# A change to a kernel

A Trainium2 kernel in raw Bass. Each change is traced through the code before it is run; then its result is given, and at the end why.

## The inputs

From the reference program:

~~~python
kernel_name = 'mk_xattn_seq_d2_seqx_r4_8b6be6'
~~~

The reference program's inputs, by name, type and shape:

~~~text
x: float32 [2, 512, 512]
ctx_1024: float32 [2, 1024, 256]
pos_1xS: int32 [1, 512]
mask_BxS_ik0: int32 [2, 512]
L0_xattn_ln_in_w: float32 [512]
L0_xattn_ln_post_attn_w: float32 [512]
L0_xattn_ln_post_cross_w: float32 [512]
L0_xattn_v_qkv: float32 [512, 1536]
L0_xattn_l_qkv: float32 [512, 1536]
L0_xattn_v_dense: float32 [512, 512]
L0_xattn_l_dense: float32 [512, 512]
L0_xattn_cq_w: float32 [512, 256]
L0_xattn_ckv_w: float32 [256, 512]
L0_xattn_cdense_w: float32 [256, 512]
L0_xattn_v_gate: float32 [512, 1376]
L0_xattn_v_up: float32 [512, 1376]
L0_xattn_v_down: float32 [1376, 512]
L0_xattn_l_gate: float32 [512, 1376]
L0_xattn_l_up: float32 [512, 1376]
L0_xattn_l_down: float32 [1376, 512]
L1_xattn_W_mem: float32 [512, 256]
L1_xattn_W_gate: float32 [512, 1024]
L1_xattn_b_gate: float32 [512]
L1_xattn_norm_w: float32 [512]
~~~

## The kernel

This version passes the check below. Parts that the changes do not touch are left out, as marked.

~~~python
import numpy as np
import concourse.bass as bass
from concourse import mybir
from contextlib import ExitStack
F32 = mybir.dt.float32
F32R = mybir.dt.float32r
BF16 = mybir.dt.bfloat16
I32 = mybir.dt.int32
U32 = mybir.dt.uint32
ALU = mybir.AluOpType
ACT = mybir.ActivationFunctionType
AX = mybir.AxisListType.X
P = 128
B, L, H = 2, 512, 512
T = B * L // P
TB = L // P
KH = H // P
NH = 16
HD = H // NH
C = 256
KC = C // P
CHD = C // NH
M = 1024
MT = M // P
F = 1376
EPS = 1e-6
NEG = -1e30
PAIRS = NH // 2
UNITS = B * PAIRS
SLOTS = 4
ONES = 96
FS = [384, 384, 384, 224]
NORMS = ["in", "cross", "mlp"]
TURNS = [(s, t) for s in NORMS for t in range(T)]
turn_no = {k: i for i, k in enumerate(TURNS)}
SMALL = 16 * (3 + B)
def rotary_table():
    inv = (1.0 / np.float32(10000.0) ** (np.arange(0, HD, 2, dtype=np.float32) / np.float32(HD))).astype(np.float32)
    a = np.outer(np.arange(L, dtype=np.float32), inv).astype(np.float32)
    return np.concatenate([np.cos(a), np.sin(a), -np.sin(a)], axis=1).astype(np.float32)
def raw32(ap):
    return ap.bitcast(F32)
def attention_steps(per_unit):
# ... lines 44 to 69 left out
def xattn_kernel(nc, x, ctx_in, pos, tt, ln_in_w, ln_attn_w, ln_cross_w, v_qkv, l_qkv, v_dense, l_dense,
                 cq_w, ckv_w, cdense_w, v_gate, v_up, v_down, l_gate, l_up, l_down,
                 W_mem, W_gate, b_gate, norm_w, out):
    x_d = x.rearrange("b l h -> (b l) h")
    ctx_d = ctx_in.rearrange("b m c -> (b m) c")
    out_d = out.rearrange("b l h -> (b l) h")
    table = nc.inline_tensor(rotary_table(), name="rotary_table")
    table_d = table.ap() if hasattr(table, "ap") else table
    qkv_w, dense_w = [l_qkv, v_qkv], [l_dense, v_dense]
    gate_w, up_w, down_w = [l_gate, v_gate], [l_up, v_up], [l_down, v_down]
    def scratch(name, shape, dt=F32):
        return nc.dram_tensor(name, shape, dt, kind="Internal").ap()
    q_scr = scratch("q_scr", [2, H, B * L])
    k_scr = scratch("k_scr", [2, H, B * L])
    v_scr = scratch("v_scr", [B * L, NH * 64], F32)
    cq_scr = scratch("cq_scr", [2, C, B * L])
    ck_scr = scratch("ck_scr", [2, C, B * M])
    cv_scr = scratch("cv_scr", [B * M, NH * 32], F32)
    ctxT_scr = scratch("ctxT_scr", [2, P, KC, B * M])
    ctx = ExitStack()
    with ctx:
        def sem(name):
            return ctx.enter_context(nc.semaphore(name))
        base = (nc.sbuf_base + 31) // 32 * 32
        place = [base]
        def sb_at(name, shape, dt, offset):
            return nc.alloc_sbuf_tensor_at(name, shape, dt, offset=offset)
        def keep(name, shape, dt):
            words = int(np.prod(shape[1:])) * (2 if dt == BF16 else 4)
            t = sb_at(name, shape, dt, place[0])
            place[0] += (words + 31) // 32 * 32
            return t
        def area(size):
            at = place[0]
            place[0] += size
            return at
        hs = keep("hs", [P, T, H], F32)
        actT_hi = keep("actT_hi", [P, KH, B * L], F32R)
        actT_lo = keep("actT_lo", [P, KH, B * L], F32R)
        ident = keep("ident", [P, P], F32)
# ... lines 110 to 112 left out
        w_row = keep("w_row", [P, H], F32)
        rot = keep("rot", [P, TB, 3 * HD // 2], F32)
        pos_i = keep("pos_i", [P, TB], I32)
# ... lines 116 to 131 left out
        KB = 1024
# ... lines 133 to 144 left out
        ctxT_hi = sb_at("ctxT_hi", [P, KC, B * M], F32R, base + 16 * KB)
        ctxT_lo = sb_at("ctxT_lo", [P, KC, B * M], F32R, base + 32 * KB)
# ... lines 147 to 188 left out
        def mem_at(name, shape, dt, cursor=mem):
            t = sb_at(name, shape, dt, cursor[0])
            cursor[0] += int(np.prod(shape[1:])) * 4
            return t
        mcT_hi = mem_at("mcT_hi", [P, KC, B * M], F32R)
        mcT_lo = mem_at("mcT_lo", [P, KC, B * M], F32R)
        mc_hi = mem_at("mc_hi", [P, MT, C], F32R)
        mc_lo = mem_at("mc_lo", [P, MT, C], F32R)
        mc_raw = mem_at("mc_raw", [P, MT, C], F32)
# ... lines 198 to 212 left out
        def ps(name, shape):
            return ctx.enter_context(nc.psum_tensor(name, shape, F32))
        banks = [ps("work0", [P, H]), ps("work1", [P, H]), ps("pair0", [P, 2, H]), ps("pair1", [P, 2, H]),
                 ps("acc0", [P, H]), ps("acc1", [P, H])]
        W0, W1, PR0, PR1, A0, A1 = range(6)
# ... lines 218 to 220 left out
        filled_as = {}
        def claim(pe, product, place_):
            n = fills[place_]
            fills[place_] += 1
            assert product not in filled_as, product
            filled_as[product] = (place_, n)
            if n:
                pe.wait_ge(bank_freed[place_], n)
            return banks[place_]
        def fill_done(mm, product):
            mm.then_inc(bank_filled[filled_as[product][0]], 1)
        def wait_filled(eng, product):
            place_, n = filled_as[product]
            eng.wait_ge(bank_filled[place_], n + 1)
            return banks[place_]
        def free(ins, product):
            ins.then_inc(bank_freed[filled_as[product][0]], 1)
        def wait_emptied(eng, product):
            place_, n = filled_as[product]
            eng.wait_ge(bank_freed[place_], n + 1)
        consts_ready = sem("consts_ready")
        rot_ready = sem("rot_ready")
        small_in = sem("small_in")
        masks_ready = sem("masks_ready")
        w_row_in = sem("w_row_in")
        ctx_in_s = [sem(f"ctx_in{i}") for i in range(4)]
        x_in = [sem(f"x_in{t}") for t in range(T)]
        raw_in = [sem(f"raw_in{i}") for i in range(2)]
        weights_ready = [sem(f"weights_ready{i}") for i in range(2)]
        high_copied = [sem(f"high_copied{i}") for i in range(2)]
        small_w_in = sem("small_w_in")
        small_w_ready = sem("small_w_ready")
        hi_done = sem("hi_done")
        stage_out = [sem(f"stage_out{i}") for i in range(2)]
        v_out = [sem(f"v_out{i}") for i in range(2)]
        ctxT_out = sem("ctxT_out")
        squares_done = sem("squares_done")
        rstd_done = sem("rstd_done")
        xs_done = sem("xs_done")
        by_sin_done = sem("by_sin_done")
        rotated = sem("rotated")
        stack_in = [sem(f"stack_in{i}") for i in range(SLOTS)]
# ... lines 263 to 268 left out
        stack_set = sem("stack_set")
        silu_done = sem("silu_done")
        hid_done = sem("hid_done")
        pool_chain = sem("pool_chain")
        dve_chain = sem("dve_chain")
        lmem_in = sem("lmem_in")
        mcT_in = sem("mcT_in")
        nmax_done = sem("nmax_done")
        exp_done = sem("exp_done")
        gate_in = sem("gate_in")
        gate_done = sem("gate_done")
        wm_hi_done = sem("wm_hi_done")
        wm_ready = sem("wm_ready")
        mc_in = sem("mc_in")
        mc_hi_done = sem("mc_hi_done")
        mc_ready = sem("mc_ready")
# ... lines 285 to 295 left out
        QKV = ("v", "k", "q")
        CQ_STEPS = [(b + 1) * TB + 2 for b in range(B)]
# ... lines 298 to 307 left out
        def weight_pieces(cut):
            s = cut_at[cut][0]
            if cut == "ckv":
                return [(ckv_hi[:, :, :], ckv_lo[:, :, :], ckv_raw[:, :, :])]
            if isinstance(cut, str):
                return [(qkv_hi[s][:, e, :, :], qkv_lo[s][:, e, :, :], qkv_raw[s][:, e, :, :]) for e in range(2)]
            fw = FS[cut[1]]
            a = KH * 2 * fw
            ends = [(P, 0, a // 2), (P, a // 2, a), (P, a, a + fw // P * H)]
            if fw % P:
                ends.append((fw % P, a + fw // P * H, a + (fw // P + 1) * H))
            return [(ff_hi[s][0:n, c0:c1], ff_lo[s][0:n, c0:c1], ff_raw[s][0:n, c0:c1]) for n, c0, c1 in ends]
# ... lines 320 to 328 left out
        def wait_weights(eng, cut):
            eng.wait_ge(weights_ready[cut_at[cut][0]], split_count[cut])
        self_steps = attention_steps(TB)
        cross_steps = attention_steps(MT)
        def three(pe, acc, stat, mov, first, last):
            s_hi, s_lo = stat
            m_hi, m_lo = mov
            pe.matmul(acc, s_hi, m_hi, start=first, stop=False)
            pe.matmul(acc, s_hi, m_lo, start=False, stop=False)
            return pe.matmul(acc, s_lo, m_hi, start=False, stop=last)
        def both(hi, lo, *key):
            return hi[key], lo[key]
        block = ctx.enter_context(nc.Block())
        @block.tensor
        def _(pe):
# ... lines 344 to 351 left out
            for n in range(B * M // L):
                for u in range(4 * n + 2, 4 * n + 4):
                    wait_emptied(pe, ("ctxT", u))
                for m in range(KC):
                    acc = claim(pe, ("kT", n, m), (A0, A1)[m])
# ... lines 357 to 366 left out
            def turn_act(stage, t):
                pe.wait_ge(xs_done, turn_no[(stage, t)] + 1)
                acc = claim(pe, ("actT", stage, t), t % 2)
                for k in range(KH):
                    mm = pe.transpose(acc[:, k * P:(k + 1) * P], xs[:, t % 2, k * P:(k + 1) * P], ident[:, :])
                fill_done(mm, ("actT", stage, t))
            for t in range(T):
                turn_act("in", t)
            def turn_rotated(c, t):
                pe.wait_ge(rotated, {"k": 0, "q": T}[c] + t + 1)
                acc = claim(pe, ("rotT", c, t), t % 2)
                for k in range(KH):
                    mm = pe.transpose(acc[:, k * P:(k + 1) * P], by_cos[:, t % 2, k * P:(k + 1) * P], ident[:, :])
                fill_done(mm, ("rotT", c, t))
# ... lines 381 to 397 left out
            def work_bank():
                work[0] += 1
                return work[0] % 2
# ... lines 401 to 489 left out
            for n in range(T + 3):
                if n < T:
                    wait_emptied(pe, ("self", "ctxT", n // TB, n % TB))
                    for e in range(2):
                        acc = claim(pe, ("dense", n, e), (A0, A1)[e])
# ... lines 495 to 513 left out
            for n in range(T + 2):
                if n < T:
                    wait_emptied(pe, ("cross", "ctxT", n // TB, n % TB))
                    acc = claim(pe, ("cdense", n), (A0, A1)[n % 2])
                    for k in range(KC):
# ... lines 519 to 581 left out
            for m in range(KC):
                acc = claim(pe, ("G", m), (A0, A1)[m])
                for k in range(KH):
                    mm = three(pe, acc[:, :], both(wm_hi, wm_lo, slice(None), k, slice(m * P, (m + 1) * P)),
                               both(wgT_hi, wgT_lo, slice(None), KH + k, slice(None)), k == 0, k == KH - 1)
                fill_done(mm, ("G", m))
            for b in range(B):
                for t in range((b + 1) * TB - 2, (b + 1) * TB):
                    wait_emptied(pe, ("hsT", t))
                for m in range(KC):
                    acc = claim(pe, ("qm", b, m), (PR0, PR1)[m])
                    for k in range(KH):
                        mm = three(pe, acc[:, 0, :], both(wm_hi, wm_lo, slice(None), k, slice(m * P, (m + 1) * P)),
                                   both(actT_hi, actT_lo, slice(None), k, slice(b * L, (b + 1) * L)), k == 0, k == KH - 1)
                    fill_done(mm, ("qm", b, m))
            pe.wait_ge(mcT_in, 32)
            for n in range(T + 2):
                if n < T:
                    b = n // TB
                    if n % TB == 0:
                        for m in range(KC):
                            wait_emptied(pe, ("qm", b, m))
                    acc = claim(pe, ("ms", n), (PR0, PR1)[n % 2])
                    for h in range(M // L):
                        c0 = b * M + h * L
                        for k in range(KC):
                            mm = three(pe, acc[:, h, :], both(qm_hi, qm_lo, slice(None), k, slice(n * P, (n + 1) * P)),
                                       both(mcT_hi, mcT_lo, slice(None), k, slice(c0, c0 + L)), k == 0, k == KC - 1)
                    fill_done(mm, ("ms", n))
                if n >= 2:
                    pe.wait_ge(am_done, n - 1)
                    acc = claim(pe, ("amT", n - 2), W0)
                    for k in range(KC):
                        mm = pe.transpose(acc[:, k * P:(k + 1) * P], am[:, k * P:(k + 1) * P], ident[:, :])
                    fill_done(mm, ("amT", n - 2))
                if 1 <= n <= T:
                    t = n - 1
# ... lines 619 to 641 left out
                if 1 <= n <= T:
                    t = n - 1
                    acc = claim(pe, ("gate", t), A1)
                    for k in range(KH):
                        three(pe, acc[:, :], both(actT_hi, actT_lo, slice(None), k, slice(t * P, (t + 1) * P)),
                              both(wgT_hi, wgT_lo, slice(None), k, slice(None)), k == 0, False)
                    pe.wait_ge(mc_ready, t // TB + 1)
                    acc = claim(pe, ("am", t), A0)
                    for m in range(MT):
                        if m % 4 == 0:
                            wait_emptied(pe, ("attnT", t, m // 4))
                        mm = three(pe, acc[:, 0:C], both(attnT_hi, attnT_lo, slice(None), m, slice(None)),
                                   both(mc_hi, mc_lo, slice(None), m, slice(None)), m == 0, m == MT - 1)
                    fill_done(mm, ("am", t))
        @block.scalar
        def _(act):
            def hi_part(product, dst, src_of):
                acc = wait_filled(act, product)
                hi_no[product] = len(hi_no) + 1
                act.activation(dst, src_of(acc), ACT.Copy).then_inc(hi_done, 1)
            def tiles(acc, n=KH):
                return acc[:, 0:n * P].rearrange("p (k t) -> p k t", k=n)
            def staged_hi(product, src_of=lambda a: a[:, :]):
                z = stage_no[product]
                if z >= 2:
                    act.wait_ge(stage_out[z % 2], 32 * (z // 2))
                hi_part(product, stage_hi[:, z % 2, :], src_of)
            def squares(stage, t, product):
                if product is None:
                    act.wait_ge(x_in[t], 16)
                else:
                    wait_emptied(act, product)
                before = NORMS.index(stage) * T + t
                if before:
                    act.wait_ge(squares_done, before)
                act.activation(square_out[:, :], hs[:, t, :], ACT.Square,
                               accum_out=sum_sq[:, NORMS.index(stage), t:t + 1]).then_inc(squares_done, 1)
            def act_hi(product, t, n=KH):
                hi_part(product, actT_hi[:, 0:n, t * P:(t + 1) * P], lambda a: tiles(a, n))
            def copy_high(cut, i=None):
                s = cut_at[cut][0]
                for hi, lo, raw in weight_pieces(cut)[slice(None) if i is None else slice(i, i + 1)]:
                    act.activation(hi, raw, ACT.Copy).then_inc(high_copied[s], 1)
            act.wait_ge(raw_in[1], 16)
            copy_high("ckv")
            for u in range(B * MT):
                hi_part(("ctxT", u), ctxT_hi[:, :, u * P:(u + 1) * P], lambda a: tiles(a, KC))
                if u % 2:
                    squares("in", u // 2, None)
            for n in range(B * M // L):
                for m in range(KC):
                    staged_hi(("kT", n, m))
            act.wait_ge(raw_in[0], 32)
            copy_high("v")
            act.wait_ge(consts_ready, 2)
            for u in range(B * MT):
                acc = wait_filled(act, ("cv", u))
                if u >= 2:
                    act.wait_ge(v_out[u % 2], 16 * (u // 2))
                free(act.activation(cv_tile[:, u % 2, :, 0:CHD], acc[:, 0, 0:C].rearrange("p (h d) -> p h d", h=NH),
                                    ACT.Copy), ("cv", u))
            act.wait_ge(ctxT_out, 32)
            for t in range(T):
                act_hi(("actT", "in", t), t)
            wait_filled(act, ("cv", B * MT - 1))
            act.wait_ge(raw_in[1], 16 + 32)
            copy_high("k")
            for c in ("k", "q"):
                for t in range(T):
                    staged_hi(("rotT", c, t))
                    if c == "k" and t == 0:
# ... lines 713 to 715 left out
            def attend(kind, steps, per_unit, uses_before):
                causal = kind == "self"
                scale = 1.0 / np.sqrt(HD if causal else CHD)
                for todo in steps:
                    for what, u, r in todo:
                        slot = u % SLOTS
                        if what == "max_rows":
# ... lines 723 to 735 left out
                            for part in range(2):
                                act.dma_start(raw32(q_st[slot][ONES + part:ONES + part + 1, :, :]),
                                              raw32(stage_hi[2 * part:2 * part + 2, v % 2, :])).then_inc(rows_in[slot], 16)
                        elif what == "probs":
                            n = u * per_unit + r
# ... lines 741 to 814 left out
            for m in range(KC):
                hi_part(("G", m), G_hi[:, m, :], lambda a: a[:, :])
            for m in range(KC):
                wait_filled(act, ("G", m))
            for b in range(B):
                for m in range(KC):
                    hi_part(("qm", b, m), qm_hi[:, m, b * L:(b + 1) * L], lambda a: a[:, 0, :])
            def context_hi(b):
                act.wait_ge(mc_in, 16 * (b + 1))
                if b:
                    wait_filled(act, ("am", b * TB - 1))
                act.activation(mc_hi[:, :, :], mc_raw[:, :, :], ACT.Copy).then_inc(mc_hi_done, 1)
            context_hi(0)
            for n in range(T + 2):
                if n >= 2:
                    hi_part(("amT", n - 2), amT_hi[:, :, :], lambda a: tiles(a, KC))
                if 1 <= n <= T:
                    for h in range(2):
                        hi_part(("attnT", n - 1, h), attnT_hi[:, 4 * h:4 * h + 4, :], lambda a: tiles(a, 4))
                if n < T:
                    acc = wait_filled(act, ("ms", n))
# ... lines 836 to 843 left out
                    act.wait_ge(gate_in, t + 1)
                    act.activation(stage1[:, :], stage0[:, :], ACT.Tanh, scale=0.5).then_inc(gate_done, 1)
                    act.wait_ge(fused_done, t + 1)
                    act.wait_ge(squares_done, 3 * T + t)
                    act.activation(square_out[:, :], xs[:, t % 2, :], ACT.Square,
                                   accum_out=sum_sq[:, 3, t:t + 1]).then_inc(squares_done, 1)
                if n == TB:
                    context_hi(1)
        @block.vector
        def _(dve):
            chain = [0]
            def link(ins):
                chain[0] += 1
                ins.then_inc(dve_chain, 1)
                dve.wait_ge(dve_chain, chain[0])
            def tiles(acc, n=KH):
                return acc[:, 0:n * P].rearrange("p (k t) -> p k t", k=n)
            def lo_part(product, dst, hi, src_of):
                dve.wait_ge(hi_done, hi_no[product])
                acc = banks[filled_as[product][0]]
                free(dve.tensor_tensor(dst, src_of(acc), hi.bitcast(F32), ALU.subtract), product)
            def staged_lo(product, src_of=lambda a: a[:, :]):
                z = stage_no[product]
                lo_part(product, stage_lo[:, z % 2, :], stage_hi[:, z % 2, :], src_of)
            def act_lo(product, t, n=KH):
                cols = slice(t * P, (t + 1) * P)
                lo_part(product, actT_lo[:, 0:n, cols], actT_hi[:, 0:n, cols], lambda a: tiles(a, n))
            def normed(stage, t):
                no = turn_no[(stage, t)]
                dve.wait_ge(rstd_done, no + 1)
                if no >= 2:
                    wait_filled(dve, ("actT", *TURNS[no - 2]))
                dve.scalar_tensor_tensor(out=xs[:, t % 2, :], in0=hs[:, t, :],
                                         scalar=rstd[:, NORMS.index(stage), t:t + 1], in1=w_row[:, :],
                                         op0=ALU.mult, op1=ALU.mult).then_inc(xs_done, 1)
            dve.wait_ge(small_in, SMALL)
            link(dve.tensor_scalar(eq_tmp[:, :], tt_next[:, :], 1.0, None, ALU.is_equal))
            link(dve.tensor_scalar(is_l[:, :], tt_now[:, :], 1.0, None, ALU.is_equal))
            link(dve.tensor_tensor(is_v[:, :], is_l[:, :], eq_tmp[:, :], ALU.mult))
            link(dve.tensor_scalar(is_l[:, :], is_v[:, :], -1.0, 1.0, ALU.mult, ALU.add))
            masks = [is_l, is_v]
            for u in range(B * MT):
                lo_part(("ctxT", u), ctxT_lo[:, :, u * P:(u + 1) * P], ctxT_hi[:, :, u * P:(u + 1) * P],
                        lambda a: tiles(a, KC))
            for n in range(B * M // L):
                for m in range(KC):
                    staged_lo(("kT", n, m))
            dve.wait_ge(w_row_in, 16)
            for t in range(T):
                normed("in", t)
                if t >= 1:
                    act_lo(("actT", "in", t - 1), t - 1)
            act_lo(("actT", "in", T - 1), T - 1)
            dve.wait_ge(rot_ready, 16 * TB)
            wait_filled(dve, ("cv", B * MT - 1))
            for v in range(2):
                dve.wait_ge(v_out[v], 16 * MT)
            done_mix = 0
            for ci, c in enumerate(QKV):
                for t in range(T):
                    for e in range(2):
                        acc = wait_filled(dve, ("qkv", c, t, e))
                        if c == "v":
                            if e == 0 and t >= 2:
                                dve.wait_ge(v_out[t % 2], 16 * (MT + t // 2))
                            if e == 0 and t < 2:
                                dve.wait_ge(consts_ready, 3)
# ... lines 911 to 940 left out
            def attend(kind, steps, per_unit):
                causal = kind == "self"
                before = 0 if causal else UNITS
                for todo in steps:
                    for what, u, r in todo:
# ... lines 946 to 986 left out
                        elif what == "turn_back":
                            acc = wait_filled(dve, (kind, "PVT", u))
                            pair = u % PAIRS
                            if u == PAIRS:
                                for i in range(TB):
                                    wait_filled(dve, (kind, "ctxT", 0, i))
                            if causal:
                                v4 = acc[:, :].rearrange("p (i j d) -> p i j d", i=TB, j=2)
# ... lines 995 to 1016 left out
            attend("self", self_steps, TB)
            dve.wait_ge(w_row_in, 32)
            for n in range(T + 3):
                if n < T:
# ... lines 1021 to 1034 left out
            attend("cross", cross_steps, MT)
            dve.wait_ge(w_row_in, 48)
            for n in range(T + 2):
                if n < T:
# ... lines 1039 to 1081 left out
            for g in range(KC + 2 * KH):
                hi, lo = (wmT_hi[:, g, :], wmT_lo[:, g, :]) if g < KC else (wgT_hi[:, g - KC, :], wgT_lo[:, g - KC, :])
                lo_part(("wT", g), lo, hi, lambda a: a[:, :])
            dve.wait_ge(wm_hi_done, 1)
            dve.tensor_tensor(wm_lo[:, :, :], wm_raw[:, :, :], wm_hi[:, :, :].bitcast(F32), ALU.subtract).then_inc(wm_ready, 1)
            for t in range(T):
                act_lo(("hsT", t), t)
            for m in range(KC):
                lo_part(("G", m), G_lo[:, m, :], G_hi[:, m, :], lambda a: a[:, :])
            for b in range(B):
                for m in range(KC):
                    cols = slice(b * L, (b + 1) * L)
                    lo_part(("qm", b, m), qm_lo[:, m, cols], qm_hi[:, m, cols], lambda a: a[:, 0, :])
            def context_lo(b):
                dve.wait_ge(mc_hi_done, b + 1)
                dve.tensor_tensor(mc_lo[:, :, :], mc_raw[:, :, :], mc_hi[:, :, :].bitcast(F32), ALU.subtract).then_inc(mc_ready, 1)
            context_lo(0)
            dve.wait_ge(w_row_in, 80)
            for n in range(T + 3):
                if 2 <= n < T + 2:
                    lo_part(("amT", n - 2), amT_lo[:, :, :], amT_hi[:, :, :], lambda a: tiles(a, KC))
                if n < T:
                    acc = wait_filled(dve, ("ms", n))
# ... lines 1105 to 1108 left out
                if 1 <= n <= T:
                    for h in range(2):
                        lo_part(("attnT", n - 1, h), attnT_lo[:, 4 * h:4 * h + 4, :], attnT_hi[:, 4 * h:4 * h + 4, :],
                                lambda a: tiles(a, 4))
                if n >= 3:
                    t = n - 3
                    dve.wait_ge(rstd_done, 3 * T + t + 1)
                    dve.scalar_tensor_tensor(out=xs[:, t % 2, :], in0=xs[:, t % 2, :], scalar=rstd[:, 3, t:t + 1],
                                             in1=w_row[:, :], op0=ALU.mult, op1=ALU.mult).then_inc(row_done, 1)
                if 2 <= n < T + 2:
                    t = n - 2
# ... lines 1120 to 1134 left out
                    dve.scalar_tensor_tensor(out=xs[:, t % 2, :], in0=stage0[:, :], scalar=0.5,
                                             in1=hs[:, t, :], op0=ALU.mult, op1=ALU.add).then_inc(fused_done, 1)
                if n < T:
                    dve.wait_ge(exp_done, n + 1)
# ... lines 1139 to 1143 left out
                    if t >= 1:
                        wait_filled(dve, ("amT", t - 1))
                    ins = dve.tensor_scalar(am[:, :], acc[:, 0:C], inv_den[:, t % 2, 0, 0:1], None, ALU.mult)
                    free(ins, ("am", t))
                    wait_emptied(dve, ("am", t))
                    dve.sem_inc(am_done, 1)
                if n == TB:
                    context_lo(1)
        @block.gpsimd
        def _(pool):
            chain = [0]
            def link(ins):
                chain[0] += 1
                ins.then_inc(pool_chain, 1)
                pool.wait_ge(pool_chain, chain[0])
            pool.memset(tt_next[:, :], 0).then_inc(next_zeroed, 1)
            link(pool.memset(ident[:, :], 0.0))
            pool.affine_select(out=ident[:, :], in_=ident[:, :], compare_op=ALU.not_equal, fill=1.0, base=0,
                               pattern=[[-1, P]], channel_multiplier=1).then_inc(consts_ready, 1)
            pool.memset(cv_tile[:, :, :, CHD:2 * CHD], 1.0).then_inc(consts_ready, 1)
            link(pool.memset(minus_half[:, :], -0.5))
            pool.wait_ge(small_in, SMALL)
            for i in range(TB):
                pool.indirect_dma_start(rot[:, i, :], None, table_d[:, :],
                                        bass.IndirectOffsetOnAxis(ap=pos_i[:, i:i + 1].bitcast(U32), axis=0))\
                    .then_inc(rot_ready, 16)
            def split(hi, lo, raw, ready):
                link(pool.tensor_copy(hi, raw))
                pool.tensor_tensor(lo, raw, hi.bitcast(F32), ALU.subtract).then_inc(ready, 1)
            def take_rest(cut):
                s = cut_at[cut][0]
                for i, (hi, lo, raw) in enumerate(weight_pieces(cut)):
                    pool.wait_ge(high_copied[s], copy_before[cut] + i + 1)
                    pool.tensor_tensor(lo, raw, hi.bitcast(F32), ALU.subtract).then_inc(weights_ready[s], 1)
            def norm_scale(stage, t):
                i = NORMS.index(stage)
                pool.wait_ge(squares_done, i * T + t + 1)
                link(pool.tensor_scalar(sum_sq[:, i, t:t + 1], sum_sq[:, i, t:t + 1], 1.0 / H, EPS, ALU.mult, ALU.add))
                pool.tensor_tensor(rstd[:, i, t:t + 1], sum_sq[:, i, t:t + 1], minus_half[:, :], ALU.pow).then_inc(rstd_done, 1)
# ... lines 1183 to 1192 left out
            for t in range(T):
                norm_scale("in", t)
                if t == 1:
                    take_rest("v")
            wait_filled(pool, ("cv", B * MT - 1))
            pool.memset(v_tile[:, :, :, HD:64], 1.0).then_inc(consts_ready, 1)
            take_rest("k")
            done = 0
            for c in ("k", "q"):
                for t in range(T):
                    wait_emptied(pool, ("qkv", c, t, 1))
                    if t == 0 and c == "k":
                        pool.wait_ge(rot_ready, 16 * TB)
                    if done >= 2:
                        pool.wait_ge(rotated, done - 1)
                    m4 = mixed[:, t % 2, :].rearrange("p (h a d) -> p h a d", h=NH, a=2)
                    b4 = by_sin[:, t % 2, :].rearrange("p (h a d) -> p h a d", h=NH, a=2)
                    hd = HD // 2
                    sin = rot[:, t % TB, hd:2 * hd].unsqueeze(1).to_broadcast([P, NH, hd])
                    nsin = rot[:, t % TB, 2 * hd:3 * hd].unsqueeze(1).to_broadcast([P, NH, hd])
                    pool.tensor_tensor(b4[:, :, 0, :], m4[:, :, 1, :], nsin, ALU.mult)
                    pool.tensor_tensor(b4[:, :, 1, :], m4[:, :, 0, :], sin, ALU.mult).then_inc(by_sin_done, 1)
# ... lines 1215 to 1217 left out
            for v in range(2):
                pool.wait_ge(v_out[v], 16 * (MT + T // 2))
            pool.wait_ge(by_sin_done, 2 * T)
            for s in range(SLOTS):
                pool.memset(raw32(k_st[s][ONES:ONES + 2, :, :]), 1.0).then_inc(stack_set, 1)
                pool.wait_ge(stack_set, s + 1)
            wait_filled(pool, ("qkv", "q", T - 1, 1))
# ... lines 1225 to 1231 left out
            for s in range(SLOTS):
                wait_filled(pool, ("self", "PV", UNITS - SLOTS + s))
                for r0 in (32, 64):
                    link(pool.memset(raw32(q_st[s][r0:r0 + 32, :, :]), 0.0))
                    link(pool.memset(raw32(k_st[s][r0:r0 + 32, :, :]), 0.0))
                pool.memset(raw32(k_st[s][ONES:ONES + 2, :, :]), 1.0).then_inc(stack_set, 1)
                pool.wait_ge(stack_set, SLOTS + s + 1)
            for t in range(T):
# ... lines 1240 to 1253 left out
        def _(sp):
            def rows(w):
                return w.rearrange("(k p) n -> p k n", p=P)
            def row_on_all(v):
                return v.rearrange("(a n) -> a n", a=1).to_broadcast([P, H])
            def load_cut(c):
                s = cut_at[c][0]
                for e in range(2):
                    if c == "dense":
                        src = rows(dense_w[e])
                    else:
                        j = ("q", "k", "v").index(c)
                        src = rows(qkv_w[e])[:, :, j * H:(j + 1) * H]
                    sp.dma_start(qkv_raw[s][:, e, :, :], src).then_inc(raw_in[s], 16)
            def load_context(d):
                sp.dma_start(ctx_tile[:, 2 * (d % 4):2 * (d % 4) + 2, :],
                             ctx_d[2 * d * P:(2 * d + 2) * P, :].rearrange("(u p) c -> p u c", p=P)).then_inc(ctx_in_s[d % 4], 16)
            load_context(0)
            sp.dma_start(ckv_raw[:, :, :], rows(ckv_w)).then_inc(raw_in[1], 16)
            for d in range(1, 4):
                load_context(d)
            with nc.allow_non_contiguous_dma(reason="one small column per token tile"):
                sp.wait_ge(next_zeroed, 1)
                sp.dma_start(pos_i[:, :], pos.rearrange("a (i p) -> p (a i)", p=P)).then_inc(small_in, 16)
                sp.dma_start(tt_now[:, :], tt.rearrange("b (i p) -> p (b i)", p=P)).then_inc(small_in, 16)
                shifted = tt.rearrange("b (i p) -> p b i", p=P)
                sp.dma_start(tt_next[0:P - 1, :].rearrange("p (b i) -> p b i", b=B), shifted[1:P, :, :]).then_inc(small_in, 16)
                for b in range(B):
                    sp.dma_start(tt_next[P - 1:P, b * TB:(b + 1) * TB - 1], shifted[0:1, b, 1:TB]).then_inc(small_in, 16)
            for d in range(4, B * MT // 2):
                wait_filled(sp, ("ctxT", 2 * (d - 4)))
                wait_filled(sp, ("ctxT", 2 * (d - 4) + 1))
                load_context(d)
                t = d - 4
                sp.dma_start(hs[:, t, :], x_d[t * P:(t + 1) * P, :]).then_inc(x_in[t], 16)
            for t in range(4, T):
                sp.dma_start(hs[:, t, :], x_d[t * P:(t + 1) * P, :]).then_inc(x_in[t], 16)
            sp.dma_start(w_row[:, :], row_on_all(ln_in_w)).then_inc(w_row_in, 16)
            load_cut("v")
            def store_staged(product, dst, view):
                z = stage_no[product]
                wait_emptied(sp, product)
                sp.dma_start(dst[0], view(raw32(stage_hi[:, z % 2, :]))).then_inc(stage_out[z % 2], 16)
                sp.dma_start(dst[1], view(raw32(stage_lo[:, z % 2, :]))).then_inc(stage_out[z % 2], 16)
            def stored(product):
                n = stage_no[product] + 1
                sp.wait_ge(stage_out[0], 32 * ((n + 1) // 2))
                sp.wait_ge(stage_out[1], 32 * (n // 2))
            def load_stack(kind, u, uses_before):
# ... lines 1303 to 1307 left out
                for row, part_q, part_k in ((0, 0, 0), (1, 0, 1), (2, 1, 0)):
                    feats = slice(2 * pair * w, (2 * pair + 2) * w)
                    sp.dma_start(raw32(q_st[slot][row * w:(row + 1) * w, :, :]),
                                 scr_q[part_q, feats, b * L:(b + 1) * L].rearrange("(j p) n -> p j n", j=2)).then_inc(stack_in[slot], 16)
                    sp.dma_start(raw32(k_st[slot][row * w:(row + 1) * w, :, 0:n_k]),
                                 scr_k[part_k, feats, b * n_k:(b + 1) * n_k].rearrange("(j p) n -> p j n", j=2)).then_inc(stack_in[slot], 16)
                if kind == "self":
                    src = v_scr[b * L:(b + 1) * L, pair * 128:(pair + 1) * 128].rearrange("(k p) c -> p k c", p=P)
                    dst = v_st[slot][:, :].rearrange("p (k c) -> p k c", k=TB)
                else:
                    src = cv_scr[b * M:(b + 1) * M, pair * 64:(pair + 1) * 64].rearrange("(k p) c -> p k c", p=P)
                    dst = v_st[slot][:, :].rearrange("p (k c) -> p k c", k=MT)
                sp.dma_start(dst, src).then_inc(stack_in[slot], 16)
            for n in range(B * M // L):
                for m in range(KC):
                    d = ck_scr[:, m * P:(m + 1) * P, n * L:(n + 1) * L]
                    store_staged(("kT", n, m), (d[0], d[1]), lambda a: a)
            wait_emptied(sp, ("ctxT", B * MT - 1))
            wait_emptied(sp, ("ctxT", B * MT - 2))
            sp.dma_start(ctxT_scr[0], raw32(ctxT_hi[:, :, :])).then_inc(ctxT_out, 16)
            sp.dma_start(ctxT_scr[1], raw32(ctxT_lo[:, :, :])).then_inc(ctxT_out, 16)
            wait_weights(sp, "ckv")
            load_cut("k")
            for u in range(B * MT):
                wait_emptied(sp, ("cv", u))
                sp.dma_start(cv_scr[u * P:(u + 1) * P, :], cv_tile[:, u % 2, :, :].rearrange("p h d -> p (h d)"))\
                    .then_inc(v_out[u % 2], 16)
            wait_weights(sp, "v")
            load_cut("q")
            for t in range(T):
                wait_emptied(sp, ("qkv", "v", t, 1))
                sp.dma_start(v_scr[t * P:(t + 1) * P, :], v_tile[:, t % 2, :, :].rearrange("p h d -> p (h d)"))\
                    .then_inc(v_out[t % 2], 16)
            for c, scr in (("k", k_scr), ("q", q_scr)):
                for t in range(T):
# ... lines 1343 to 1347 left out
                    if c == "q" and t == TB - 1:
                        stored(("rotT", "q", t))
                        for i in range(2):
                            sp.wait_ge(v_out[i], 16 * (MT + T // 2))
                        load_stack("self", 0, 0)
                        load_stack("self", 1, 0)
            stored(("rotT", "q", T - 1))
            for u in range(2, UNITS):
                load_stack("self", u, 0)
                if u == 5:
# ... lines 1358 to 1360 left out
                    wait_filled(sp, ("actT", "in", T - 1))
                    sp.dma_start(w_row[:, :], row_on_all(ln_cross_w)).then_inc(w_row_in, 16)
            for b in range(B):
                for m in range(KC):
# ... lines 1365 to 1388 left out
            for u in range(SLOTS, UNITS):
                load_stack("cross", u, UNITS // SLOTS)
                if u == 5:
# ... lines 1392 to 1394 left out
                    wait_filled(sp, ("actT", "cross", T - 1))
                    sp.dma_start(w_row[:, :], row_on_all(ln_attn_w)).then_inc(w_row_in, 16)
            wait_filled(sp, ("cross", "PV", UNITS - 1))
            for n in range(1, len(ff_cuts)):
                load_ff(n)
            wait_weights(sp, ff_cuts[-2])
            sp.dma_start(wg_raw[:, :, :], rows(W_gate)).then_inc(lmem_in, 16)
            sp.dma_start(wm_raw[:, :, :], rows(W_mem)).then_inc(lmem_in, 16)
            wait_filled(sp, ("actT", "mlp", T - 1))
            sp.dma_start(w_row[:, :], row_on_all(norm_w)).then_inc(w_row_in, 16)
            sp.dma_start(bias_row[:, :], row_on_all(b_gate)).then_inc(w_row_in, 16)
            wait_filled(sp, ("down", 1, len(FS) - 1, T - 1))
            for part, dst in enumerate((mcT_hi, mcT_lo)):
                sp.dma_start(raw32(dst[:, :, :]), ctxT_scr[part]).then_inc(mcT_in, 16)
            for b in range(B):
                if b:
                    sp.wait_ge(mc_ready, b)
                sp.dma_start(mc_raw[:, :, :], ctx_d[b * M:(b + 1) * M, :].rearrange("(m p) c -> p m c", p=P)).then_inc(mc_in, 16)
            for t in range(T):
                sp.wait_ge(row_done, t + 1)
                sp.dma_start(out_d[t * P:(t + 1) * P, :], xs[:, t % 2, :]).then_inc(result_out[t % 2], 16)
            for i in range(2):
                sp.wait_ge(result_out[i], 16 * T // 2)
_INS = ["x", "ctx_1024", "pos_1xS", "mask_BxS_ik0", "L0_xattn_ln_in_w", "L0_xattn_ln_post_attn_w",
# ... lines 1419 to 1422 left out
_OUTS = [((B, L, H), "float32")]
def kernel(**inputs):
# ... lines 1425 to 1430 left out
    for name in _INS:
        a = _np.ascontiguousarray(inputs[name])
        arrays[f"in_{name}_dram"] = a
        args.append(nc.dram_tensor(f"in_{name}_dram", a.shape, _mybir.dt.from_np(a.dtype), kind="ExternalInput").ap())
    for i, (shape, dtype) in enumerate(_OUTS):
        dt = _mybir.dt.from_np(_np.dtype(dtype))
        args.append(nc.dram_tensor(f"out_{i}_dram", shape, dt, kind="ExternalOutput").ap())
# ... lines 1438 to 1442 left out
~~~

## The check

Each version is built for the chip and then run in the instruction-level simulator with its race detector on. The run must end, and the outputs must be finite and agree with the reference within bounds. A version can fail by a data race, a semaphore race, a deadlock, NaN or inf, wrong values, a read of memory that it has not written, or a refusal by the build. The simulator fills memory that was never written with NaN and refuses most reads of bytes that still belong to an earlier tile.

## Change 1, to the kernel above

~~~diff
--- before.py
+++ after.py
@@ -85,7 +85,6 @@
     cq_scr = scratch("cq_scr", [2, C, B * L])
     ck_scr = scratch("ck_scr", [2, C, B * M])
     cv_scr = scratch("cv_scr", [B * M, NH * 32], F32)
-    ctxT_scr = scratch("ctxT_scr", [2, P, KC, B * M])
     ctx = ExitStack()
     with ctx:
         def sem(name):
@@ -253,7 +252,6 @@
         hi_done = sem("hi_done")
         stage_out = [sem(f"stage_out{i}") for i in range(2)]
         v_out = [sem(f"v_out{i}") for i in range(2)]
-        ctxT_out = sem("ctxT_out")
         squares_done = sem("squares_done")
         rstd_done = sem("rstd_done")
         xs_done = sem("xs_done")
@@ -272,7 +270,6 @@
         pool_chain = sem("pool_chain")
         dve_chain = sem("dve_chain")
         lmem_in = sem("lmem_in")
-        mcT_in = sem("mcT_in")
         nmax_done = sem("nmax_done")
         exp_done = sem("exp_done")
         gate_in = sem("gate_in")
@@ -594,13 +591,25 @@
                         mm = three(pe, acc[:, 0, :], both(wm_hi, wm_lo, slice(None), k, slice(m * P, (m + 1) * P)),
                                    both(actT_hi, actT_lo, slice(None), k, slice(b * L, (b + 1) * L)), k == 0, k == KH - 1)
                     fill_done(mm, ("qm", b, m))
-            pe.wait_ge(mcT_in, 32)
+            def turn_context(b):
+                pe.wait_ge(mc_in, 16 * (b + 1))
+                for g in range(TB):
+                    product = ("mcT", b, g)
+                    acc = claim(pe, product, (W0, W1)[g % 2])
+                    for k in range(KC):
+                        for u in range(2):
+                            mm = pe.transpose(acc[:, (2 * k + u) * P:(2 * k + u + 1) * P],
+                                              mc_raw[:, 2 * g + u, k * P:(k + 1) * P], ident[:, :])
+                    fill_done(mm, product)
+            turn_context(0)
             for n in range(T + 2):
                 if n < T:
                     b = n // TB
                     if n % TB == 0:
                         for m in range(KC):
                             wait_emptied(pe, ("qm", b, m))
+                        for g in range(TB - 2, TB):
+                            wait_emptied(pe, ("mcT", b, g))
                     acc = claim(pe, ("ms", n), (PR0, PR1)[n % 2])
                     for h in range(M // L):
                         c0 = b * M + h * L
@@ -653,6 +662,8 @@
                         mm = three(pe, acc[:, 0:C], both(attnT_hi, attnT_lo, slice(None), m, slice(None)),
                                    both(mc_hi, mc_lo, slice(None), m, slice(None)), m == 0, m == MT - 1)
                     fill_done(mm, ("am", t))
+                if n == TB - 2:
+                    turn_context(1)
         @block.scalar
         def _(act):
             def hi_part(product, dst, src_of):
@@ -686,13 +697,13 @@
             copy_high("ckv")
             for u in range(B * MT):
                 hi_part(("ctxT", u), ctxT_hi[:, :, u * P:(u + 1) * P], lambda a: tiles(a, KC))
-                if u % 2:
-                    squares("in", u // 2, None)
             for n in range(B * M // L):
                 for m in range(KC):
                     staged_hi(("kT", n, m))
             act.wait_ge(raw_in[0], 32)
             copy_high("v")
+            for t in range(T):
+                squares("in", t, None)
             act.wait_ge(consts_ready, 2)
             for u in range(B * MT):
                 acc = wait_filled(act, ("cv", u))
@@ -700,10 +711,9 @@
                     act.wait_ge(v_out[u % 2], 16 * (u // 2))
                 free(act.activation(cv_tile[:, u % 2, :, 0:CHD], acc[:, 0, 0:C].rearrange("p (h d) -> p h d", h=NH),
                                     ACT.Copy), ("cv", u))
-            act.wait_ge(ctxT_out, 32)
+            wait_filled(act, ("cv", B * MT - 1))
             for t in range(T):
                 act_hi(("actT", "in", t), t)
-            wait_filled(act, ("cv", B * MT - 1))
             act.wait_ge(raw_in[1], 16 + 32)
             copy_high("k")
             for c in ("k", "q"):
@@ -824,6 +834,11 @@
                 if b:
                     wait_filled(act, ("am", b * TB - 1))
                 act.activation(mc_hi[:, :, :], mc_raw[:, :, :], ACT.Copy).then_inc(mc_hi_done, 1)
+            def turned_context(b):
+                for g in range(TB):
+                    cols = slice((b * MT + 2 * g) * P, (b * MT + 2 * g + 2) * P)
+                    hi_part(("mcT", b, g), mcT_hi[:, :, cols], lambda a: a[:, :].rearrange("p (k t) -> p k t", k=KC))
+            turned_context(0)
             context_hi(0)
             for n in range(T + 2):
                 if n >= 2:
@@ -847,6 +862,8 @@
                     act.wait_ge(squares_done, 3 * T + t)
                     act.activation(square_out[:, :], xs[:, t % 2, :], ACT.Square,
                                    accum_out=sum_sq[:, 3, t:t + 1]).then_inc(squares_done, 1)
+                if n == TB - 2:
+                    turned_context(1)
                 if n == TB:
                     context_hi(1)
         @block.vector
@@ -876,18 +893,18 @@
                 dve.scalar_tensor_tensor(out=xs[:, t % 2, :], in0=hs[:, t, :],
                                          scalar=rstd[:, NORMS.index(stage), t:t + 1], in1=w_row[:, :],
                                          op0=ALU.mult, op1=ALU.mult).then_inc(xs_done, 1)
+            for u in range(B * MT):
+                lo_part(("ctxT", u), ctxT_lo[:, :, u * P:(u + 1) * P], ctxT_hi[:, :, u * P:(u + 1) * P],
+                        lambda a: tiles(a, KC))
+            for n in range(B * M // L):
+                for m in range(KC):
+                    staged_lo(("kT", n, m))
             dve.wait_ge(small_in, SMALL)
             link(dve.tensor_scalar(eq_tmp[:, :], tt_next[:, :], 1.0, None, ALU.is_equal))
             link(dve.tensor_scalar(is_l[:, :], tt_now[:, :], 1.0, None, ALU.is_equal))
             link(dve.tensor_tensor(is_v[:, :], is_l[:, :], eq_tmp[:, :], ALU.mult))
             link(dve.tensor_scalar(is_l[:, :], is_v[:, :], -1.0, 1.0, ALU.mult, ALU.add))
             masks = [is_l, is_v]
-            for u in range(B * MT):
-                lo_part(("ctxT", u), ctxT_lo[:, :, u * P:(u + 1) * P], ctxT_hi[:, :, u * P:(u + 1) * P],
-                        lambda a: tiles(a, KC))
-            for n in range(B * M // L):
-                for m in range(KC):
-                    staged_lo(("kT", n, m))
             dve.wait_ge(w_row_in, 16)
             for t in range(T):
                 normed("in", t)
@@ -1095,6 +1112,12 @@
             def context_lo(b):
                 dve.wait_ge(mc_hi_done, b + 1)
                 dve.tensor_tensor(mc_lo[:, :, :], mc_raw[:, :, :], mc_hi[:, :, :].bitcast(F32), ALU.subtract).then_inc(mc_ready, 1)
+            def turned_context(b):
+                for g in range(TB):
+                    cols = slice((b * MT + 2 * g) * P, (b * MT + 2 * g + 2) * P)
+                    lo_part(("mcT", b, g), mcT_lo[:, :, cols], mcT_hi[:, :, cols],
+                            lambda a: a[:, :].rearrange("p (k t) -> p k t", k=KC))
+            turned_context(0)
             context_lo(0)
             dve.wait_ge(w_row_in, 80)
             for n in range(T + 3):
@@ -1147,6 +1170,8 @@
                     free(ins, ("am", t))
                     wait_emptied(dve, ("am", t))
                     dve.sem_inc(am_done, 1)
+                if n == TB - 2:
+                    turned_context(1)
                 if n == TB:
                     context_lo(1)
         @block.gpsimd
@@ -1162,11 +1187,6 @@
                                pattern=[[-1, P]], channel_multiplier=1).then_inc(consts_ready, 1)
             pool.memset(cv_tile[:, :, :, CHD:2 * CHD], 1.0).then_inc(consts_ready, 1)
             link(pool.memset(minus_half[:, :], -0.5))
-            pool.wait_ge(small_in, SMALL)
-            for i in range(TB):
-                pool.indirect_dma_start(rot[:, i, :], None, table_d[:, :],
-                                        bass.IndirectOffsetOnAxis(ap=pos_i[:, i:i + 1].bitcast(U32), axis=0))\
-                    .then_inc(rot_ready, 16)
             def split(hi, lo, raw, ready):
                 link(pool.tensor_copy(hi, raw))
                 pool.tensor_tensor(lo, raw, hi.bitcast(F32), ALU.subtract).then_inc(ready, 1)
@@ -1197,6 +1217,11 @@
             wait_filled(pool, ("cv", B * MT - 1))
             pool.memset(v_tile[:, :, :, HD:64], 1.0).then_inc(consts_ready, 1)
             take_rest("k")
+            pool.wait_ge(small_in, SMALL)
+            for i in range(TB):
+                pool.indirect_dma_start(rot[:, i, :], None, table_d[:, :],
+                                        bass.IndirectOffsetOnAxis(ap=pos_i[:, i:i + 1].bitcast(U32), axis=0))\
+                    .then_inc(rot_ready, 16)
             done = 0
             for c in ("k", "q"):
                 for t in range(T):
@@ -1272,6 +1297,17 @@
             sp.dma_start(ckv_raw[:, :, :], rows(ckv_w)).then_inc(raw_in[1], 16)
             for d in range(1, 4):
                 load_context(d)
+            for d in range(4, B * MT // 2):
+                wait_filled(sp, ("ctxT", 2 * (d - 4)))
+                wait_filled(sp, ("ctxT", 2 * (d - 4) + 1))
+                load_context(d)
+                if d % 2:
+                    t = (d - 5) // 2
+                    sp.dma_start(hs[:, t, :], x_d[t * P:(t + 1) * P, :]).then_inc(x_in[t], 16)
+            load_cut("v")
+            for t in range(2, T):
+                sp.dma_start(hs[:, t, :], x_d[t * P:(t + 1) * P, :]).then_inc(x_in[t], 16)
+            sp.dma_start(w_row[:, :], row_on_all(ln_in_w)).then_inc(w_row_in, 16)
             with nc.allow_non_contiguous_dma(reason="one small column per token tile"):
                 sp.wait_ge(next_zeroed, 1)
                 sp.dma_start(pos_i[:, :], pos.rearrange("a (i p) -> p (a i)", p=P)).then_inc(small_in, 16)
@@ -1280,16 +1316,6 @@
                 sp.dma_start(tt_next[0:P - 1, :].rearrange("p (b i) -> p b i", b=B), shifted[1:P, :, :]).then_inc(small_in, 16)
                 for b in range(B):
                     sp.dma_start(tt_next[P - 1:P, b * TB:(b + 1) * TB - 1], shifted[0:1, b, 1:TB]).then_inc(small_in, 16)
-            for d in range(4, B * MT // 2):
-                wait_filled(sp, ("ctxT", 2 * (d - 4)))
-                wait_filled(sp, ("ctxT", 2 * (d - 4) + 1))
-                load_context(d)
-                t = d - 4
-                sp.dma_start(hs[:, t, :], x_d[t * P:(t + 1) * P, :]).then_inc(x_in[t], 16)
-            for t in range(4, T):
-                sp.dma_start(hs[:, t, :], x_d[t * P:(t + 1) * P, :]).then_inc(x_in[t], 16)
-            sp.dma_start(w_row[:, :], row_on_all(ln_in_w)).then_inc(w_row_in, 16)
-            load_cut("v")
             def store_staged(product, dst, view):
                 z = stage_no[product]
                 wait_emptied(sp, product)
@@ -1322,10 +1348,6 @@
                 for m in range(KC):
                     d = ck_scr[:, m * P:(m + 1) * P, n * L:(n + 1) * L]
                     store_staged(("kT", n, m), (d[0], d[1]), lambda a: a)
-            wait_emptied(sp, ("ctxT", B * MT - 1))
-            wait_emptied(sp, ("ctxT", B * MT - 2))
-            sp.dma_start(ctxT_scr[0], raw32(ctxT_hi[:, :, :])).then_inc(ctxT_out, 16)
-            sp.dma_start(ctxT_scr[1], raw32(ctxT_lo[:, :, :])).then_inc(ctxT_out, 16)
             wait_weights(sp, "ckv")
             load_cut("k")
             for u in range(B * MT):
@@ -1404,11 +1426,10 @@
             sp.dma_start(w_row[:, :], row_on_all(norm_w)).then_inc(w_row_in, 16)
             sp.dma_start(bias_row[:, :], row_on_all(b_gate)).then_inc(w_row_in, 16)
             wait_filled(sp, ("down", 1, len(FS) - 1, T - 1))
-            for part, dst in enumerate((mcT_hi, mcT_lo)):
-                sp.dma_start(raw32(dst[:, :, :]), ctxT_scr[part]).then_inc(mcT_in, 16)
             for b in range(B):
                 if b:
                     sp.wait_ge(mc_ready, b)
+                    wait_filled(sp, ("mcT", b - 1, TB - 1))
                 sp.dma_start(mc_raw[:, :, :], ctx_d[b * M:(b + 1) * M, :].rearrange("(m p) c -> p m c", p=P)).then_inc(mc_in, 16)
             for t in range(T):
                 sp.wait_ge(row_done, t + 1)
~~~

### Trace

1. The diff, in order.
- `ctxT_scr`, `ctxT_out` and `mcT_in` go.
- PE: `turn_context(b)` transposes `mc_raw` into W0/W1 as four products ("mcT", b, g). It is called before the memory loop and at the end of trip n = TB-2 = 2. "ms" gains waits on g = 2, 3.
- ACT: `squares("in", t)` moves behind `copy_high("v")`; the `ctxT_out` wait goes and the last-"cv" wait moves before `act_hi`; `turned_context` is added.
- DVE: ctxT/kT low parts move ahead of the masks; `turned_context` is added.
- Pool: the `rot` gather moves behind `take_rest("k")`.
- SP: loads are reordered, the ctxT store and mcT load go, and the second `mc_raw` load gains a wait.

2. Who writes ctxT's bytes later? `hs` takes T*H*4 = 16 KiB from base, so `actT_hi` starts at base + 16 KiB, exactly `ctxT_hi`, and `actT_lo` coincides with `ctxT_lo` at 32 KiB. The removed `act.wait_ge(ctxT_out, 32)` guarded the DMA's reads, which are gone. The last remaining readers are the PE's kT and cv products. `wait_filled(act, ("cv", B * MT - 1))` now stands before `act_hi`, and the cv loop had already waited for every u up to 15. For the low half, DVE's `act_lo` waits on the `hi_done` of an ACT copy issued after that wait. Both overwrites are ordered.

3. SP also lost `wait_emptied` on ctxT 14 and 15. What relied on them? The next load is `load_cut("k")`, behind `wait_weights(sp, "ckv")` and behind kT stores, each behind `wait_emptied(sp, product)`; the final kT needs all ctxT columns. Nothing is left exposed.

4. SP's early loads. B*MT = 16, so d = 4..7. At d = 4 the waits are on tiles 0 and 1; at d = 7, on 6 and 7. x tiles: d = 5 gives t = 0, d = 7 gives t = 1, and `range(2, T)` gives 2..7, so all eight `x_in` semaphores are raised once. `load_cut("v")` still follows the d = 7 waits. The x loads come no earlier relative to ctxT than before. `next_zeroed` still precedes the `tt_next` loads.

5. Could delayed squares stall a cycle? ACT needs `raw_in[0]` = 32 and `x_in[t]`, both issued by SP before any store. ACT's kT copies need `stage_out` for z >= 2, from SP stores reached after the small loads, whose only wait is the Pool's first memset. kT needs ckv weights; `take_rest("ckv")` is not printed, but the printed Pool code from `norm_scale` on lacks it and cv must have it, so it sits ahead of the `norm_scale` loop. `square_out`'s placement is left out; no verdict can rest on it. `squares_done` still counts 1..8 in order.

6. DVE first does ctxT and kT, then waits `small_in`. SP issues those DMAs before `store_staged`, so DVE's kT low parts do not hold them back. The mask links keep chain values 1..4, and masks are written before the QKV mix.

7. The `rot` gather is now behind `take_rest("k")`, while DVE waits `rot_ready, 16 * TB` before consuming any "qkv". Is that circular? Pool needs cv 15 filled and `high_copied` for k. ACT reaches `copy_high("k")` after eight `act_hi` and `raw_in[1]` = 48. The actT banks are freed by DVE's `act_lo`, all of which precede the `rot_ready` wait. SP's `load_cut("k")` follows only kT stores and ckv weights; its v stores, which need qkv freed, come later. So k is copied, the gather runs and DVE proceeds. `pos_i` is covered by Pool's moved `small_in` wait, and Pool's own read of `rot` waits on `rot_ready`.

8. First trips of `turn_context(0)`. g = 0 takes W0, g = 1 W1, g = 2 W0 again, which `claim` holds until DVE's `lo_part` frees g = 0. ACT issues G, qm, mcT; DVE issues G, qm, mcT, in PE order. `mc_in` >= 16 covers `mc_raw`. Output: column (2k+u)*128, up to 512 fp32 = 2 KiB, one bank; the operands are F32 with `ident` F32, and TensorE writes PSUM. Rearranged with k = 2, t = u*128 + p, landing at column b*1024 + (2g+u)*128 + p, the row order of `(m p) c -> p m c`. The values and the layout agree with what "ms" reads.

9. Is each mcT byte written before "ms" 0? PE waits for g = 2 and 3 freed; W0 and W1 counts make g = 0 and 1 freed too. A free follows DVE's subtract, which follows ACT's `hi_done`. Old mcT DMAs were allowed after ("down", ...) filled; the new writes come later still, in the same buffers.

10. Reuse of `mc_raw`. SP's second load waits `mc_ready` >= 1, so ACT's and DVE's reads are done, and `wait_filled(sp, ("mcT", 0, 3))`, on W1. Do g = 0..2 also stand finished? The Trainium skill's TensorE page says matmuls complete in program order, and a transpose is a matmul, so yes. PE's wait for 16 on `mc_in` is passed before the second increment can start; the 32 wait has only that second DMA to add.

11. Trip n = 2 with batch 1. PE: ms 2, amT 0, attnT 1, the end of gate 0, mctx 0, gate 1, am 1, then mcT (1, 0..3). ACT: amT 0, attnT 1, ms 2, tanh for t = 0, square after `fused_done` 1, then mcT. DVE: amT 0, row maxima of ms 2, attnT 1, fused for t = 0, am 1, then mcT. Could a claim wait on something behind it? W0/W1 claims wait on frees of amT 0, attnT 1 and mctx 0, all earlier on DVE; DVE's am 1 is earlier on PE; ACT's `fused_done` comes from DVE before am 1. mcT (1, 2) waits on DVE's low part of (1, 0), which waits only on ACT's copy. PE's lines 619-641 are left out, but claims count any extra bank use. SP's batch-1 load depends only on pre-loop events.

12. Last uses. At n = 4 PE waits mcT (1, 2) and (1, 3), freed at DVE's end of trip 2. Trip 3 still reads columns 0..1023 while batch 1 occupies 1024..2047: disjoint. `context_hi(1)` at n = 4 waits `mc_in` 32 and am 3 filled, unchanged. n = 8, 9 skip "ms".

13. Bank collisions: `claim` waits for every earlier free, and DVE's free follows ACT's read through `hi_done`, so ACT and DVE take turns in W0/W1.

14. No fault found. The riskiest new access is the reload of `mc_raw` under the transposes, closed by `wait_filled(sp, ("mcT", b - 1, TB - 1))` beside `mc_ready`; next is the gather delayed behind k, which step 7 shows acyclic. The unseen placement of `square_out` leaves some doubt. The forecast is a pass.

Verdict before the run: it passes the check (chance of passing: 87 in 100).

### Result

The version passed the check.

## Why change 1 passed

A near version deadlocked:

~~~text
DeadlockException: Deadlock detected!
simulate(): machine quiescent with 67 timeline(s) still parked — deadlock:
  core 0 I-12005: parked on SemWait { wait: SyncWait { sync_type: semaphore, id: 137, ant_name: Some("hi_done"), wait_mode: sem_ge_imm, wait_value: Some(183), wait_reg: None }, receive_overhead_ns: 7 }
  core 0 I-12564: parked on SemWait { wait: SyncWait { sync_type: semaphore, id: 142, ant_name: Some("squares_done"), wait_mode: sem_ge_imm, wait_value: Some(26), wait_reg: None }, receive_overhead_ns: 35 }
[cut]
~~~

From that version to this one:

~~~diff
--- before.py
+++ after.py
@@ -596,5 +596,5 @@
                 for g in range(TB):
                     product = ("mcT", b, g)
-                    acc = claim(pe, product, (A0, A1)[g % 2])
+                    acc = claim(pe, product, (W0, W1)[g % 2])
                     for k in range(KC):
                         for u in range(2):
~~~

The place that could most easily have broken is the bank that `turn_context(1)` claims at the end of trip 2. In that trip the printed PE code opens a product, in A1, that stays open: `acc = claim(pe, ("gate", t), A1)` for t = 1, whose `three(...)` calls pass `False` as `last`, with no `fill_done` after them. The gate must be finished in a later trip, in lines that are left out. DVE's gate work under `t = n - 2` reaches t = 1 only in trip 3, behind its own `turned_context(1)`.

The rule is in the code: `claim` parks PE until every earlier product of that bank is freed. With `(A0, A1)[g % 2]`, ("mcT", 1, 1) waits for gate 1 to be freed, which cannot happen until PE and DVE pass this very point. With `acc = claim(pe, product, (W0, W1)[g % 2])` no open gate is in the bank; amT 0, in W0, is freed by DVE's low part earlier in trip 2.

The near run's message fits. The wait on `hi_done` >= 183 is likely DVE in `turned_context(1)`. The wait on `squares_done` >= 26 is likely Pool's 3*8 + 1 + 1, the norm of t = 1, whose square follows the fused row of trip 3. The message names neither engine nor bank.

On a chip. No chip run of this version is shown, and a pass in the simulator leaves that open.

The trace in hindsight. The forecast was right. Step 11 decided it by asking whether a claim could wait on something behind it, but it never noted that gate 1 holds A1 open across the trip, the fact that makes the bank choice matter. Its words on attnT 1 in W0/W1 rest on left-out lines, and "claims count any extra bank use" closes nothing: the near version counts claims as well and deadlocks.

Step 3 is false in "the final kT needs all ctxT columns": the last kT, n = 3, waits for tiles 14 and 15 and covers columns 1536 to 2047, 4 of 16 tiles.

Step 5's `square_out` doubt is settled by the pass, for the simulator only.

To carry over. When a new product is put in a PSUM bank in the middle of a pipelined loop, list which products are still open in that bank at that trip, and check that each one's last matmul and its free come before the claim on every engine involved.
